# Moving one 1250-row table from gathers to the one-hot path, with a three-slot id ring and a new staging layout

A Trainium2 kernel in raw Bass, reviewed for correctness before it was run.

## The reference

~~~python
import numpy as np
import jax
import jax.numpy as jnp
def _softmax(x, axis=-1):
    return jax.nn.softmax(x, axis=axis)
def _gelu(x):
    return jax.nn.gelu(x, approximate=True)
def _silu(x):
    return jax.nn.silu(x)
def _sigmoid(x):
    return jax.nn.sigmoid(x)
def _layernorm(x, axis=-1, eps=1e-05):
    m = jnp.mean(x, axis=axis, keepdims=True)
    v = jnp.var(x, axis=axis, keepdims=True)
    return (x - m) / jnp.sqrt(v + eps)
def _scatter_add(tgt, idx, src, axis=0):
    return tgt.at[idx].add(src)
def _segment_sum(src, seg, n):
    return jax.ops.segment_sum(src, seg, n)
kernel_name = 'mk_dlrm_tower_d1_rec_r8_432acd'
def setup_inputs(seed: int=0):
    np.random.seed(seed)
    _w = jnp.asarray
    def _rec_inputs():
        import jax
        import jax.numpy as jnp
        _tk = jax.random.key(seed)
        ids = jnp.stack([jax.random.randint(jax.random.fold_in(_tk, 200 + f), (2048,), 0, v, jnp.int32) for f, v in enumerate([12500, 1250, 12500, 1000, 125000, 12500, 1250, 1250, 1250, 1000, 12500, 1250, 1000, 1250, 1000, 1250, 12500, 12500, 1000, 1250, 1000, 1250, 1000, 1250, 1000, 1250])], axis=1)
        tbl_0 = 0.05 * jax.random.normal(jax.random.fold_in(_tk, 500 + 0), (12500, 128), jnp.float32)
        tbl_1 = 0.05 * jax.random.normal(jax.random.fold_in(_tk, 500 + 1), (1250, 128), jnp.float32)
        tbl_2 = 0.05 * jax.random.normal(jax.random.fold_in(_tk, 500 + 2), (12500, 128), jnp.float32)
        tbl_3 = 0.05 * jax.random.normal(jax.random.fold_in(_tk, 500 + 3), (1000, 128), jnp.float32)
        tbl_4 = 0.05 * jax.random.normal(jax.random.fold_in(_tk, 500 + 4), (125000, 128), jnp.float32)
        tbl_5 = 0.05 * jax.random.normal(jax.random.fold_in(_tk, 500 + 5), (12500, 128), jnp.float32)
        tbl_6 = 0.05 * jax.random.normal(jax.random.fold_in(_tk, 500 + 6), (1250, 128), jnp.float32)
        tbl_7 = 0.05 * jax.random.normal(jax.random.fold_in(_tk, 500 + 7), (1250, 128), jnp.float32)
        tbl_8 = 0.05 * jax.random.normal(jax.random.fold_in(_tk, 500 + 8), (1250, 128), jnp.float32)
        tbl_9 = 0.05 * jax.random.normal(jax.random.fold_in(_tk, 500 + 9), (1000, 128), jnp.float32)
        tbl_10 = 0.05 * jax.random.normal(jax.random.fold_in(_tk, 500 + 10), (12500, 128), jnp.float32)
        tbl_11 = 0.05 * jax.random.normal(jax.random.fold_in(_tk, 500 + 11), (1250, 128), jnp.float32)
        tbl_12 = 0.05 * jax.random.normal(jax.random.fold_in(_tk, 500 + 12), (1000, 128), jnp.float32)
        tbl_13 = 0.05 * jax.random.normal(jax.random.fold_in(_tk, 500 + 13), (1250, 128), jnp.float32)
        tbl_14 = 0.05 * jax.random.normal(jax.random.fold_in(_tk, 500 + 14), (1000, 128), jnp.float32)
        tbl_15 = 0.05 * jax.random.normal(jax.random.fold_in(_tk, 500 + 15), (1250, 128), jnp.float32)
        tbl_16 = 0.05 * jax.random.normal(jax.random.fold_in(_tk, 500 + 16), (12500, 128), jnp.float32)
        tbl_17 = 0.05 * jax.random.normal(jax.random.fold_in(_tk, 500 + 17), (12500, 128), jnp.float32)
        tbl_18 = 0.05 * jax.random.normal(jax.random.fold_in(_tk, 500 + 18), (1000, 128), jnp.float32)
        tbl_19 = 0.05 * jax.random.normal(jax.random.fold_in(_tk, 500 + 19), (1250, 128), jnp.float32)
        tbl_20 = 0.05 * jax.random.normal(jax.random.fold_in(_tk, 500 + 20), (1000, 128), jnp.float32)
        tbl_21 = 0.05 * jax.random.normal(jax.random.fold_in(_tk, 500 + 21), (1250, 128), jnp.float32)
        tbl_22 = 0.05 * jax.random.normal(jax.random.fold_in(_tk, 500 + 22), (1000, 128), jnp.float32)
        tbl_23 = 0.05 * jax.random.normal(jax.random.fold_in(_tk, 500 + 23), (1250, 128), jnp.float32)
        tbl_24 = 0.05 * jax.random.normal(jax.random.fold_in(_tk, 500 + 24), (1000, 128), jnp.float32)
        tbl_25 = 0.05 * jax.random.normal(jax.random.fold_in(_tk, 500 + 25), (1250, 128), jnp.float32)
        _rk = jax.random.fold_in(_tk, 7)
        r_dense_output = -0.000520686 + 1.00062 * jax.random.normal(jax.random.fold_in(_rk, 101), (2048, 128), jnp.float32)
        W_top1 = 0.0405887 * jax.random.normal(jax.random.fold_in(_tk, 801), (607, 512), jnp.float32)
        W_top2 = 0.0441942 * jax.random.normal(jax.random.fold_in(_tk, 802), (512, 256), jnp.float32)
        W_top3 = 0.0625 * jax.random.normal(jax.random.fold_in(_tk, 803), (256, 1), jnp.float32)
        b_top1 = jnp.zeros((512,), jnp.float32)
        b_top2 = jnp.zeros((256,), jnp.float32)
        return (r_dense_output, ids, tbl_0, tbl_1, tbl_2, tbl_3, tbl_4, tbl_5, tbl_6, tbl_7, tbl_8, tbl_9, tbl_10, tbl_11, tbl_12, tbl_13, tbl_14, tbl_15, tbl_16, tbl_17, tbl_18, tbl_19, tbl_20, tbl_21, tbl_22, tbl_23, tbl_24, tbl_25, W_top1, b_top1, W_top2, b_top2, W_top3)
    r_dense_output, ids, tbl_0, tbl_1, tbl_2, tbl_3, tbl_4, tbl_5, tbl_6, tbl_7, tbl_8, tbl_9, tbl_10, tbl_11, tbl_12, tbl_13, tbl_14, tbl_15, tbl_16, tbl_17, tbl_18, tbl_19, tbl_20, tbl_21, tbl_22, tbl_23, tbl_24, tbl_25, W_top1, b_top1, W_top2, b_top2, W_top3 = _rec_inputs()
    def _L0_rec_setup():
        import jax, jax.numpy as jnp
        import numpy as np
        B, NUM_SPARSE, D = (2048, 26, 128)
        key = jax.random.key(seed)
        k1, k2 = jax.random.split(key)
        dense_output = jax.random.normal(k1, (B, D), dtype=jnp.float32)
        embeddings = jax.random.normal(k2, (B, NUM_SPARSE, D), dtype=jnp.float32)
        return {'dense_output': dense_output, 'embeddings': embeddings}
    _L0_rec_all = _L0_rec_setup()
    _L0_rec_in = {k: v for k, v in _L0_rec_all.items() if k in ()}
    del _L0_rec_all
    return {'r_dense_output': r_dense_output, 'ids': ids, 'tbl_0': tbl_0, 'tbl_1': tbl_1, 'tbl_2': tbl_2, 'tbl_3': tbl_3, 'tbl_4': tbl_4, 'tbl_5': tbl_5, 'tbl_6': tbl_6, 'tbl_7': tbl_7, 'tbl_8': tbl_8, 'tbl_9': tbl_9, 'tbl_10': tbl_10, 'tbl_11': tbl_11, 'tbl_12': tbl_12, 'tbl_13': tbl_13, 'tbl_14': tbl_14, 'tbl_15': tbl_15, 'tbl_16': tbl_16, 'tbl_17': tbl_17, 'tbl_18': tbl_18, 'tbl_19': tbl_19, 'tbl_20': tbl_20, 'tbl_21': tbl_21, 'tbl_22': tbl_22, 'tbl_23': tbl_23, 'tbl_24': tbl_24, 'tbl_25': tbl_25, 'W_top1': W_top1, 'b_top1': b_top1, 'W_top2': W_top2, 'b_top2': b_top2, 'W_top3': W_top3}
def reference(r_dense_output, ids, tbl_0, tbl_1, tbl_2, tbl_3, tbl_4, tbl_5, tbl_6, tbl_7, tbl_8, tbl_9, tbl_10, tbl_11, tbl_12, tbl_13, tbl_14, tbl_15, tbl_16, tbl_17, tbl_18, tbl_19, tbl_20, tbl_21, tbl_22, tbl_23, tbl_24, tbl_25, W_top1, b_top1, W_top2, b_top2, W_top3):
    import jax
    import jax.numpy as jnp
    def _L0_rec_ref(dense_output, embeddings):
        import jax, jax.numpy as jnp
        import numpy as np
        B, NUM_SPARSE, D = (2048, 26, 128)
        combined = jnp.concatenate([dense_output[:, None, :], embeddings], axis=1)
        interactions = jnp.einsum('bfd,bgd->bfg', combined, combined)
        F = combined.shape[1]
        iu, ju = jnp.triu_indices(F, k=1)
        interactions_flat = interactions[:, iu, ju]
        return jnp.concatenate([dense_output, interactions_flat], axis=1)
    e = jnp.stack([tbl_0[ids[:, 0]], tbl_1[ids[:, 1]], tbl_2[ids[:, 2]], tbl_3[ids[:, 3]], tbl_4[ids[:, 4]], tbl_5[ids[:, 5]], tbl_6[ids[:, 6]], tbl_7[ids[:, 7]], tbl_8[ids[:, 8]], tbl_9[ids[:, 9]], tbl_10[ids[:, 10]], tbl_11[ids[:, 11]], tbl_12[ids[:, 12]], tbl_13[ids[:, 13]], tbl_14[ids[:, 14]], tbl_15[ids[:, 15]], tbl_16[ids[:, 16]], tbl_17[ids[:, 17]], tbl_18[ids[:, 18]], tbl_19[ids[:, 19]], tbl_20[ids[:, 20]], tbl_21[ids[:, 21]], tbl_22[ids[:, 22]], tbl_23[ids[:, 23]], tbl_24[ids[:, 24]], tbl_25[ids[:, 25]]], axis=1)
    z = _L0_rec_ref(r_dense_output, e)
    z = z.reshape(z.shape[0], -1)
    h = jnp.concatenate([z, r_dense_output], axis=1)
    h = jnp.maximum(h @ W_top1 + b_top1, 0.0)
    h = jnp.maximum(h @ W_top2 + b_top2, 0.0)
    y = h @ W_top3
    return y
_drawn_inputs = setup_inputs
def setup_inputs(seed=0):
    import zlib
    import numpy as np
    out = dict(_drawn_inputs(seed))
    spreads = {'b_top1': (0.0, 0.1), 'b_top2': (0.0, 0.1)}
    factors = {}
    for name, (base, spread) in spreads.items():
        noise = np.random.default_rng([zlib.crc32(name.encode()), seed]).standard_normal(out[name].shape)
        drawn = base * np.exp(spread * noise) if base else spread * noise
        out[name] = jnp.asarray(drawn.astype(out[name].dtype))
    for name, factor in factors.items():
        out[name] = (out[name] * factor).astype(out[name].dtype)
    return out
~~~

## The kernel before

This version passed the check below.

~~~python
import concourse.bass as bass
from concourse import mybir
from contextlib import ExitStack
P = 128
D = 128
GROUP = 4
DUO = 2 * P
SUPER = 2 * DUO
HOT_TABLES = ((1000, 8), (1250, 0))
ROWS_P = 125
def dlrm_program(nc, dense_pairs, dense_rows, gather_idx, hot_idx, gathered, small, W1_dense, W1_pairs,
                 b1, W2, b2, w3, out):
    f32, f32r, i32 = mybir.dt.float32, mybir.dt.float32r, mybir.dt.int32
    ALU = mybir.AluOpType
    ACT = mybir.ActivationFunctionType
    batch = out.shape[0]
    DUOS, SUPERS = batch // DUO, batch // SUPER
    NG, NS = len(gathered), len(small)
    F = 1 + NG + NS
    M = F - 1
    LANE = P // GROUP
    MT = P - LANE + M
    H1, H2 = W1_dense.shape[-1], W2.shape[-1]
    M1, M2 = H1 // P, H2 // P
    PARTS = M1 + M2 + 1
    TILES = 2 * DUOS
    T_GROUPS = TILES * NG // 4
    SLOTS = 5
    G_SIZE = 16
    G_FILLS = DUO // GROUP // G_SIZE
    TILE_J = P // GROUP
    TILE_FILLS = TILE_J // G_SIZE
    ET_RING = 3
    RING = 3
    ID_RING = 2
    SPREAD_P = ROWS_P // 16 * 16
    BANKS = 5
    TABLE_K = [table.shape[0] // ROWS_P for table in small]
    TABLE_BASE = [sum(TABLE_K[:t]) for t in range(NS)]
    K_KINDS = sorted(set(TABLE_K))
    ROW_BASE = {k: sum(x for x in K_KINDS if x < k) for k in K_KINDS}
    CHUNK_K = 4
    CHUNK_LIST = []
    for t, k in enumerate(TABLE_K):
        pieces = -(-k // CHUNK_K)
        ends = [k * (i + 1) // pieces for i in range(pieces)]
        CHUNK_LIST += [(t, start, end - start) for start, end in zip([0] + ends, ends)]
    CHUNKS = len(CHUNK_LIST)
    HOT_FILLS = -(-NS // 2)
    FILL_FIRST = [min(c for c in range(CHUNKS) if CHUNK_LIST[c][0] // 2 == i) for i in range(HOT_FILLS)]
    FILL_LAST = [max(c for c in range(CHUNKS) if CHUNK_LIST[c][0] // 2 == i) for i in range(HOT_FILLS)]
    FIRST = -(-2 * NG // 4) * 4
    COLUMNS = [range(1 + 4 * b, min(5 + 4 * b, F)) for b in range(-(-(F - 1) // 4))]
    C_BANKS = len(COLUMNS)
    BLOCKS = [[range(1, 3), range(3, 5)]] + [[c] for c in COLUMNS[1:]]
    KP = 3
    PAIRS = KP * P
    block_base, rows_so_far = {}, 0
    for blocks in BLOCKS:
        for block in blocks:
            block_base[block] = rows_so_far
            rows_so_far += len(block) * (block[-1])
    assert rows_so_far == PAIRS
    def layers(u, piece):
        return ([("C", u, piece, b) for b in range(C_BANKS)] + [("K", u, piece, k) for k in range(KP)] +
                [("part", u, piece, p) for p in range(PARTS)])
    def columns_of(u, piece):
        if u < SUPERS - 1:
            return slice(0, P)
        return slice(0, P - TILE_J) if piece == 0 else slice(P - TILE_J, P)
    HALVES = range(2 * DUOS + 1)
    LAYERS_FROM = {0: 0, 1: C_BANKS + KP + 1, 2: C_BANKS + KP + 3, 3: C_BANKS + KP + 5, 4: C_BANKS + KP + PARTS}
    WEIGHT = {"gram": 3, "hot": 2, "C": 1, "K": 1, "part": 6}
    def spread(steps, among):
        total, passed, placed, mixed = sum(WEIGHT[x[0]] for x in among), 0, 0, []
        for x in among:
            mixed.append(x)
            passed += WEIGHT[x[0]]
            while placed < len(steps) and (placed + 1) * total <= passed * (len(steps) + 1):
                mixed.append(steps[placed])
                placed += 1
        return mixed + steps[placed:]
    def layers_of(h):
        u, quarter = h // 4 - 1, h % 4
        if u < 0 or h >= 4 * SUPERS:
            return layers(SUPERS - 1, 1) if h == 4 * SUPERS else []
        if u == SUPERS - 2:
            first = [0, C_BANKS + KP + 1, C_BANKS + KP + 4, C_BANKS + KP + PARTS, C_BANKS + KP + PARTS]
            own = layers(u, 0)[first[quarter]:first[quarter + 1]]
            return own + (layers(SUPERS - 1, 0)[:-3] if quarter == 3 else [])
        return layers(u, 0)[LAYERS_FROM[quarter]:LAYERS_FROM[quarter + 1]]
    def turns_of(h):
        return [("T", n) for n in range(T_GROUPS) if 4 * n // NG == h]
    def steps_of(h):
        d, late = divmod(h, 2)
        grams = [("gram", (h - 1) // 2, (h - 1) % 2 * TILE_FILLS + i) for i in range(TILE_FILLS)] if h else []
        if h == TILES:
            first, second = layers(SUPERS - 1, 0)[-3:], layers_of(h)
            return (grams[:1] + first[:1] + grams[1:] + first[1:2] + second[:2] + first[2:] + second[2:])
        turns = turns_of(h)
        hots = [("hot", d + late, c) for c in range(CHUNKS)] if d + late < DUOS else []
        if h == 0:
            return hots[:5] + spread(turns, hots[5:])
        hots = hots[:CHUNKS // 2] if late else hots[CHUNKS // 2:]
        steps = []
        for i in range(TILE_FILLS):
            steps += grams[i:i + 1] + hots[i:i + 1]
        after = layers_of(h)
        after = spread(hots[TILE_FILLS:], after) if after else hots[TILE_FILLS:]
        return spread(turns, steps + after)
    STEPS = [step for h in HALVES for step in steps_of(h)]
    def hot_fill(d, c):
        return ("hot", d, FILL_FIRST[CHUNK_LIST[c][0] // 2])
    def place_fills():
        ends = {hot_fill(*step[1:]) if step[0] == "hot" else step: i for i, step in enumerate(STEPS)}
        ended, used, filled, places = [-1] * BANKS, [0] * BANKS, [0] * BANKS, {}
        for i, step in enumerate(STEPS):
            if step[0] == "gram" or (step[0] == "hot" and step[2] not in FILL_FIRST):
                continue
            bank = min(range(BANKS), key=lambda x: ended[x])
            assert ended[bank] < i
            filled[bank] += step[0] != "hot"
            places[step] = (bank, used[bank], filled[bank])
            used[bank] += 1
            ended[bank] = ends[step]
        return places
    PLACE = place_fills()
    def feature_and_tile(n, i):
        return (4 * n + i) % NG, (4 * n + i) // NG
    def gram_number(d, i):
        return d * G_FILLS + i
    def chunk_number(d, c):
        return d * CHUNKS + c
    ctx = ExitStack()
    with ctx:
        def sb(name, shape, dt):
            return ctx.enter_context(nc.sbuf_tensor(name, shape, dt))
        def pb(name, shape, dt):
            return ctx.enter_context(nc.psum_tensor(name, shape, dt))
        def sem(name):
            return ctx.enter_context(nc.semaphore(name))
        def sems(name, n):
            return [sem(f"{name}{i}") for i in range(n)]
        E = sb("E", [P, SLOTS, 4, D], f32)
        ET = sb("ET", [P, ET_RING, TILE_J, GROUP, F], f32)
        tab_hi = sb("tab_hi", [P, sum(TABLE_K), D], f32r)
        tab_lo = sb("tab_lo", [P, sum(TABLE_K), D], f32r)
        one_hot = sb("one_hot", [P, RING, CHUNK_K, DUO], f32r)
        gidx = sb("gidx", [P, TILES * NG], i32)
        oidx = sb("oidx", [P, ID_RING, 2, DUO], i32)
        row_int = sb("row_int", [P, sum(K_KINDS)], i32)
        ident = sb("ident", [P, P], f32)
        S = sb("S", [P, P, F - 1], f32)
        UH = sb("UH", [P, M1 * SUPER], f32)
        U = UH[:, 0:GROUP * PAIRS].rearrange("p (s r) -> p s r", s=GROUP)
        h1 = UH[:, :].rearrange("p (m n) -> p m n", m=M1)
        Zp_hi, Zp_lo = sb("Zp_hi", [P, KP, SUPER], f32r), sb("Zp_lo", [P, KP, SUPER], f32r)
        w1p_hi, w1p_lo = sb("w1p_hi", [P, KP, H1], f32r), sb("w1p_lo", [P, KP, H1], f32r)
        Zd = sb("Zd", [P, SUPER], f32)
        dense = sb("dense", [P, 2, DUO], f32)
        w1d = sb("w1d", [P, H1], f32)
        h2 = sb("h2", [P, M2, SUPER], f32)
        w2 = sb("w2", [P, M1, H2], f32)
        w3s = sb("w3s", [P, M2], f32)
        b1s, b2s = sb("b1s", [P, M1], f32), sb("b2s", [P, M2], f32)
        Y = sb("Y", [P, SUPERS * GROUP], f32)
        Y_last = oidx[0:TILE_J, 0, 0, 0:GROUP].bitcast(f32)
        psB = [pb(f"psB{i}", [P, 512], f32) for i in range(BANKS)]
        psR = pb("psR", [P, 512], f32)
        psG = [pb(f"psG{i}", [P, 512], f32) for i in range(2)]
        staging = [(ET[:, ET_RING - 1].rearrange("p j s f -> p (j s f)"), 3),
                   (S[:, :, :].rearrange("p j f -> p (j f)"), 3), (UH[:, :], 2),
                   (Zp_hi[:, :, :].rearrange("p k n -> p (k n)").bitcast(f32), 1),
                   (Zp_lo[:, :, :].rearrange("p k n -> p (k n)").bitcast(f32), 1)]
        raw_places = [(tile, i) for tile, many in staging for i in range(many)]
        def raw_table(h):
            tile, i = raw_places[h]
            return tile[0:ROWS_P, i * TABLE_K[h] * D:(i + 1) * TABLE_K[h] * D]
        def table_rows(tab, h):
            return tab[0:ROWS_P, TABLE_BASE[h]:TABLE_BASE[h] + TABLE_K[h]].rearrange("p k d -> p (k d)")
        raw_w1p = UH[:, 0:KP * H1].rearrange("p (k n) -> p k n", k=KP)
        raw_w1d = S[:, :, :].rearrange("p j f -> p (j f)")[:, P * (F - 1) - 2 * H1:].rearrange(
            "p (a n) -> p a n", a=2)
        gidx_in = sems("gidx_in", 2)
        dense_in = sems("dense_in", 2)
        Zd_in = sem("Zd_in")
        oidx_in = sems("oidx_in", ID_RING)
        dense_out = sem("dense_out")
        table_in = sems("table_in", NS)
        w1d_in, w1p_in, weights_in = sem("w1d_in"), sem("w1p_in"), sem("weights_in")
        gathered_in = sems("gathered_in", SLOTS)
        Y_out = sem("Y_out")
        zeroed, ident_ready, row_id_ready = sem("zeroed"), sem("ident_ready"), sem("row_id_ready")
        row_int_ready = sem("row_int_ready")
        hi_ready, lo_ready = sem("hi_ready"), sem("lo_ready")
        w1d_ready, w1_hi_ready, w1_lo_ready = sem("w1d_ready"), sem("w1_hi_ready"), sem("w1_lo_ready")
        Zp_hi_ready = sem("Zp_hi_ready")
        bank_full, bank_out = sems("bank_full", BANKS), sems("bank_out", BANKS)
        G_full, G_out = sems("G_full", 2), sems("G_out", 2)
        G_cleared = sem("G_cleared")
        hot_full, hot_used = sems("hot_full", RING), sems("hot_used", RING)
        def wait_count(eng, sem_, count):
            if count > 0:
                eng.wait_ge(sem_, count)
        def wait_full(eng, fill):
            bank, _, filled = PLACE[fill]
            eng.wait_ge(bank_full[bank], filled)
            return psB[bank], bank_out[bank]
        def wait_empty(eng, fill):
            bank, used, _ = PLACE[fill]
            wait_count(eng, bank_out[bank], used)
            return psB[bank], bank_full[bank]
        def wait_out(eng, fill):
            bank, used, _ = PLACE[fill]
            eng.wait_ge(bank_out[bank], used + 1)
        block = ctx.enter_context(nc.Block())
        @block.gpsimd
        def _(pool):
            for k in K_KINDS:
                nc.gpsimd.iota(row_int[:, ROW_BASE[k]:ROW_BASE[k] + k], pattern=[[1, k]], base=0,
                               channel_multiplier=k).then_inc(row_int_ready, 1)
            nc.gpsimd.memset(ident[:, :], 0.0).then_inc(zeroed, 1)
            pool.wait_ge(zeroed, 1)
            nc.gpsimd.affine_select(out=ident[:, :], in_=ident[:, :], compare_op=ALU.not_equal,
                                    fill=1.0, base=0, pattern=[[-1, P]],
                                    channel_multiplier=1).then_inc(ident_ready, 1)
            pool.wait_ge(ident_ready, 1)
            pool.wait_ge(gidx_in[0], 16)
            for n in range(T_GROUPS):
                if n == FIRST // 4:
                    pool.wait_ge(gidx_in[1], 16)
                if n >= SLOTS:
                    wait_full(pool, ("T", n - SLOTS))
                for i in range(4):
                    nc.gpsimd.indirect_dma_start(
                        E[:, n % SLOTS, i, :], None, gathered[feature_and_tile(n, i)[0]],
                        bass.IndirectOffsetOnAxis(ap=gidx[:, 4 * n + i:4 * n + i + 1], axis=0),
                    ).then_inc(gathered_in[n % SLOTS], 16)
        @block.sync
        def _(sp):
            def load_oidx(n):
                d, first = n // HOT_FILLS, n % HOT_FILLS * 2
                many = min(2, NS - first)
                sp.dma_start(oidx[:, n % ID_RING, 0:many].rearrange("p t n -> p (t n)"),
                             hot_idx[d, first * DUO:(first + many) * DUO].partition_broadcast(P)
                             ).then_inc(oidx_in[n % ID_RING], 16)
            def load_dense(d):
                sp.dma_start(dense[:, d % 2], dense_pairs[d]).then_inc(dense_in[d % 2], 16)
            def load_table(h):
                rows = small[h].rearrange("(p k) d -> p (k d)", k=TABLE_K[h])
                for part in (slice(0, SPREAD_P), slice(SPREAD_P, ROWS_P)):
                    sp.dma_start(raw_table(h)[part], rows[part]).then_inc(table_in[h], 16)
            sp.dma_start(gidx[:, 0:FIRST], gather_idx[:, 0:FIRST]).then_inc(gidx_in[0], 16)
            load_oidx(0)
            for h in range(NS):
                load_table(h)
                if h == 2:
                    load_oidx(1)
                    load_dense(0)
            sp.dma_start(gidx[:, FIRST:], gather_idx[:, FIRST:]).then_inc(gidx_in[1], 16)
            load_dense(1)
            def load_weights():
                sp.wait_ge(lo_ready, NS)
                sp.dma_start(raw_w1d, W1_dense.rearrange("a p n -> p a n")).then_inc(w1d_in, 16)
                sp.dma_start(raw_w1p, W1_pairs.rearrange("(k p) n -> p k n", k=KP)).then_inc(w1p_in, 16)
                sp.dma_start(w2[:, :, :], W2.rearrange("(k p) n -> p k n", p=P)).then_inc(weights_in, 16)
                sp.dma_start(b1s[:, :], b1).then_inc(weights_in, 16)
                sp.dma_start(b2s[:, :], b2).then_inc(weights_in, 16)
                sp.dma_start(w3s[:, :], w3).then_inc(weights_in, 16)
                sp.dma_start(Zd[:, :], dense_rows[0]).then_inc(Zd_in, 16)
            for h in HALVES:
                for step in steps_of(h):
                    if step[0] == "hot" and step[2] in FILL_LAST:
                        n = step[1] * HOT_FILLS + FILL_LAST.index(step[2]) + ID_RING
                        if n < DUOS * HOT_FILLS:
                            m = chunk_number(step[1], step[2])
                            sp.wait_ge(hot_full[m % RING], m // RING + 1)
                            load_oidx(n)
                            if n == HOT_FILLS + 1:
                                load_weights()
                    elif step[0] == "gram" and step[2] == G_FILLS - 1 and step[1] + 2 < DUOS:
                        sp.wait_ge(dense_out, step[1] + 1)
                        load_dense(step[1] + 2)
                    elif step[0] == "part" and step[3] == M1 - 1 and step[1] + 1 < SUPERS:
                        wait_full(sp, step)
                        sp.dma_start(Zd[:, :], dense_rows[step[1] + 1]).then_inc(Zd_in, 16)
            rows = out.rearrange("(p c) o -> p (c o)", p=P)
            last = (SUPERS - 1) * GROUP
            wait_out(sp, ("part", SUPERS - 1, 0, PARTS - 1))
            sp.dma_start(rows[:, 0:last], Y[:, 0:last]).then_inc(Y_out, 16)
            sp.dma_start(rows[0:P - TILE_J, last:], Y[0:P - TILE_J, last:]).then_inc(Y_out, 16)
            wait_out(sp, ("part", SUPERS - 1, 1, PARTS - 1))
            sp.dma_start(rows[P - TILE_J:, last:], Y_last).then_inc(Y_out, 16)
            sp.wait_ge(Y_out, 16 * 3)
        @block.tensor
        def _(pe):
            def turn_gathered(n):
                pe.wait_ge(gathered_in[n % SLOTS], 64 * (n // SLOTS + 1))
                bank, full = wait_empty(pe, ("T", n))
                for i in range(4):
                    turned = nc.tensor.transpose(bank[:, i * P:(i + 1) * P],
                                                 E[:, n % SLOTS, i, :], ident[:, :])
                turned.then_inc(full, 1)
            def hot_chunk(d, c):
                m, bank = chunk_number(d, c), psB[PLACE[hot_fill(d, c)][0]]
                t, k0, many = CHUNK_LIST[c]
                if c in FILL_FIRST:
                    wait_empty(pe, hot_fill(d, c))
                if d == 0 and k0 == 0:
                    pe.wait_ge(lo_ready, t + 1)
                pe.wait_ge(hot_full[m % RING], m // RING + 1)
                for i in range(many):
                    for tab in (tab_hi, tab_lo):
                        product = nc.tensor.matmul(
                            bank[:, t % 2 * DUO:(t % 2 + 1) * DUO], tab[0:ROWS_P, TABLE_BASE[t] + k0 + i, :],
                            one_hot[0:ROWS_P, m % RING, i, :],
                            start=(k0 + i == 0 and tab is tab_hi),
                            stop=(k0 + i == TABLE_K[t] - 1 and tab is tab_lo))
                product.then_inc(hot_used[m % RING], 1)
            def wait_ET(tile):
                last = {}
                for fill in ([("T", n) for n in range(tile * NG // 4, ((tile + 1) * NG - 1) // 4 + 1)] +
                             [("hot", tile // 2, c) for c in FILL_FIRST]):
                    bank, used, _ = PLACE[fill]
                    last[bank] = max(last.get(bank, 0), used + 1)
                for bank, count in last.items():
                    pe.wait_ge(bank_out[bank], count)
                pe.wait_ge(dense_out, tile // 2 + 1)
            def gram_fill(d, i):
                g, tile = gram_number(d, i), 2 * d + i // TILE_FILLS
                if i % TILE_FILLS == 0:
                    wait_ET(tile)
                wait_count(pe, G_out[g % 2], g // 2)
                for a in range(G_SIZE):
                    j = i % TILE_FILLS * G_SIZE + a
                    for q in range(GROUP):
                        gram = nc.tensor.matmul(psG[g % 2][q * LANE:q * LANE + M, a * M:(a + 1) * M],
                                                ET[:, tile % ET_RING, j, q, 0:M],
                                                ET[:, tile % ET_RING, j, q, 1:F], start=True, stop=True)
                gram.then_inc(G_full[g % 2], 1)
            def turn_columns(u, piece, b):
                js = columns_of(u, piece)
                n = js.stop - js.start
                if b == 0:
                    for i in (js.stop // G_SIZE - 2, js.stop // G_SIZE - 1):
                        g = gram_number(2 * u, i)
                        pe.wait_ge(G_out[g % 2], g // 2 + 1)
                bank, full = wait_empty(pe, ("C", u, piece, b))
                for i, c in enumerate(COLUMNS[b]):
                    turned = nc.tensor.transpose(bank[0:n, i * P:i * P + MT], S[0:MT, js, c - 1],
                                                 ident[0:MT, 0:MT])
                turned.then_inc(full, 1)
            def turn_pairs(u, piece, kp):
                js = columns_of(u, piece)
                n = js.stop - js.start
                if kp == 0:
                    last = {}
                    for b in range(C_BANKS):
                        bank, used, _ = PLACE["C", u, piece, b]
                        last[bank] = used + 1
                    for bank, count in last.items():
                        pe.wait_ge(bank_out[bank], count)
                bank, full = wait_empty(pe, ("K", u, piece, kp))
                for s in range(GROUP):
                    turned = nc.tensor.transpose(bank[:, s * n:(s + 1) * n],
                                                 U[0:n, s, kp * P:(kp + 1) * P], ident[0:n, 0:n])
                turned.then_inc(full, 1)
            def perceptron_part(u, piece, p):
                bank, full = wait_empty(pe, ("part", u, piece, p))
                js = columns_of(u, piece)
                n = js.stop - js.start
                N = GROUP * n
                def written(other):
                    wait_out(pe, ("part", u, piece, other))
                if p < M1:
                    cols = slice(p * P, (p + 1) * P)
                    if p == 0:
                        pe.wait_ge(Zd_in, 16 * (u + 1))
                    nc.tensor.matmul(bank[:, 0:N], w1d[:, cols],
                                     Zd[:, :].rearrange("p (s j) -> p s j", s=GROUP)[:, :, js],
                                     start=True, stop=False)
                    for kp in range(KP):
                        if p == 0:
                            wait_out(pe, ("K", u, piece, kp))
                        for w, z in ((w1p_hi, Zp_hi), (w1p_hi, Zp_lo), (w1p_lo, Zp_hi)):
                            layer = nc.tensor.matmul(bank[:, 0:N], w[:, kp, cols], z[:, kp, 0:N],
                                                     start=False, stop=(kp == KP - 1 and w is w1p_lo))
                elif p < M1 + M2:
                    cols = slice((p - M1) * P, (p - M1 + 1) * P)
                    for q in range(M1):
                        if p == M1:
                            written(q)
                        layer = nc.tensor.matmul(bank[:, 0:N], w2[:, q, cols], h1[:, q, 0:N],
                                                 start=(q == 0), stop=(q == M1 - 1))
                else:
                    for q in range(M2):
                        written(M1 + q)
                    for s in range(GROUP):
                        for q in range(M2):
                            layer = nc.tensor.matmul(bank[0:n, s:s + 1], h2[:, q, s * n:(s + 1) * n],
                                                     w3s[:, q:q + 1], start=(q == 0), stop=(q == M2 - 1))
                layer.then_inc(full, 1)
            pe.wait_ge(ident_ready, 1)
            for h in HALVES:
                if h == 1:
                    pe.wait_ge(G_cleared, 2)
                if h == 4:
                    pe.wait_ge(weights_in, 16 * 4)
                    pe.wait_ge(w1d_ready, 1)
                    pe.wait_ge(w1_lo_ready, 1)
                for step in steps_of(h):
                    if step[0] == "T":
                        turn_gathered(step[1])
                    elif step[0] == "hot":
                        hot_chunk(step[1], step[2])
                    elif step[0] == "gram":
                        gram_fill(step[1], step[2])
                    elif step[0] == "C":
                        turn_columns(*step[1:])
                    elif step[0] == "K":
                        turn_pairs(*step[1:])
                    elif step[0] == "part":
                        perceptron_part(*step[1:])
        def on_scalar(b):
            return b % 2 == 0
        def copy_out(eng, psum, sbuf):
            return nc.scalar.copy(sbuf, psum) if eng is nc.scalar else nc.vector.tensor_copy(sbuf, psum)
        def gram_rows(d, i):
            j0 = d % 2 * G_FILLS * G_SIZE + i * G_SIZE
            return S[0:MT, j0:j0 + G_SIZE, :]
        def empty_columns(eng, u, piece, b):
            bank, emptied = wait_full(eng, ("C", u, piece, b))
            js = columns_of(u, piece)
            rows = slice(0, js.stop - js.start)
            for block in BLOCKS[b]:
                n, high, base = len(block), block[-1], block_base[block]
                at = block[0] - COLUMNS[b][0]
                turned = bank[rows, at * P:(at + n) * P].rearrange("p (c s f) -> p s c f", c=n, s=GROUP)
                copied = copy_out(eng, turned[:, :, :, 0:high],
                                  U[rows, :, base:base + n * high].rearrange("p s (c f) -> p s c f", c=n))
            copied.then_inc(emptied, 1)
        def empty_part(eng, u, piece, p):
            bank, emptied = wait_full(eng, ("part", u, piece, p))
            js = columns_of(u, piece)
            n = js.stop - js.start
            N = GROUP * n
            if p == PARTS - 1 and js.start:
                done = nc.scalar.copy(Y_last, bank[0:n, 0:GROUP])
            elif p == PARTS - 1:
                done = nc.scalar.copy(Y[0:n, u * GROUP:(u + 1) * GROUP], bank[0:n, 0:GROUP])
            else:
                bias = b1s[:, p:p + 1] if p < M1 else b2s[:, p - M1:p - M1 + 1]
                dst = h1[:, p, 0:N] if p < M1 else h2[:, p - M1, 0:N]
                if eng is nc.scalar:
                    done = nc.scalar.activation(dst, bank[:, 0:N], ACT.Relu, bias=bias)
                else:
                    done = nc.vector.tensor_scalar(dst, bank[:, 0:N], bias, 0.0, ALU.add, ALU.max)
            done.then_inc(emptied, 1)
        @block.scalar
        def _(act):
            def round_table(h):
                act.wait_ge(table_in[h], 32)
                nc.scalar.copy(table_rows(tab_hi, h), raw_table(h)).then_inc(hi_ready, 1)
            def round_W1():
                act.wait_ge(w1p_in, 16)
                nc.scalar.copy(w1p_hi[:, :, :], raw_w1p).then_inc(w1_hi_ready, 1)
            def features(tile, f, n):
                return ET[:, tile % ET_RING].rearrange("p j s f -> p f j s")[:, f:f + n]
            def empty_gathered(n):
                bank, emptied = wait_full(act, ("T", n))
                if 4 * n % (2 * NG) < 4:
                    place_dense(4 * n // (2 * NG))
                for tile in sorted({feature_and_tile(n, i)[1] for i in range(4)}):
                    places = [i for i in range(4) if feature_and_tile(n, i)[1] == tile]
                    i, many = places[0], len(places)
                    copied = nc.scalar.copy(
                        features(tile, 1 + feature_and_tile(n, i)[0], many),
                        bank[:, i * P:(i + many) * P].rearrange("p (f j s) -> p f j s", f=many, s=GROUP))
                copied.then_inc(emptied, 1)
            def place_dense(d):
                act.wait_ge(dense_in[d % 2], 16 * (d // 2 + 1))
                for half in range(2):
                    placed = nc.scalar.copy(ET[:, (2 * d + half) % ET_RING, :, :, 0],
                                            dense[:, d % 2, half * P:(half + 1) * P].rearrange(
                                                "p (j s) -> p j s", s=GROUP))
                placed.then_inc(dense_out, 1)
            def empty_hot(d, c):
                m, bank = chunk_number(d, c), PLACE[hot_fill(d, c)][0]
                act.wait_ge(hot_used[m % RING], m // RING + 1)
                first = CHUNK_LIST[c][0] // 2 * 2
                many = min(2, NS - first)
                for half in range(2):
                    copied = nc.scalar.copy(
                        features(2 * d + half, 1 + NG + first, many),
                        psB[bank][:, 0:many * DUO].rearrange("p (f t j s) -> p t f j s", f=many, t=2, s=GROUP)[:, half])
                copied.then_inc(bank_out[bank], 1)
            def empty_gram(d, i):
                g = gram_number(d, i)
                act.wait_ge(G_full[g % 2], g // 2 + 1)
                nc.scalar.copy(gram_rows(d, i),
                               psG[g % 2][0:MT, 0:G_SIZE * M].rearrange("p (a f) -> p a f", a=G_SIZE)
                               ).then_inc(G_out[g % 2], 1)
            def round_pairs(u, piece, kp):
                bank, _ = wait_full(act, ("K", u, piece, kp))
                js = columns_of(u, piece)
                N = GROUP * (js.stop - js.start)
                nc.scalar.copy(Zp_hi[:, kp, 0:N], bank[:, 0:N]).then_inc(Zp_hi_ready, 1)
            for h in range(2):
                round_table(h)
            rounded_tables = 2
            for h in HALVES:
                if h == 1:
                    act.wait_ge(lo_ready, NS)
                if h == 2:
                    round_W1()
                    act.wait_ge(w1d_ready, 1)
                if h == 4:
                    act.wait_ge(weights_in, 16 * 4)
                    act.wait_ge(w1_lo_ready, 1)
                for step in steps_of(h):
                    if step[0] == "T":
                        empty_gathered(step[1])
                    elif step[0] == "hot":
                        if step[1] == 0 and step[2] % 2 == 0 and rounded_tables < NS:
                            round_table(rounded_tables)
                            rounded_tables += 1
                        if step[2] in FILL_LAST:
                            empty_hot(step[1], step[2])
                    elif step[0] == "gram":
                        empty_gram(step[1], step[2])
                    elif step[0] == "C" and on_scalar(step[3]):
                        empty_columns(nc.scalar, *step[1:])
                    elif step[0] == "K":
                        round_pairs(*step[1:])
                    elif step[0] == "part" and step[3] % 2 == 0:
                        empty_part(nc.scalar, *step[1:])
        @block.vector
        def _(dve):
            def build_one_hot(m):
                d, c = m // CHUNKS, m % CHUNKS
                t, k0, many = CHUNK_LIST[c]
                n = d * HOT_FILLS + t // 2
                if c in FILL_FIRST:
                    dve.wait_ge(oidx_in[n % ID_RING], 16 * (n // ID_RING + 1))
                wait_count(dve, hot_used[m % RING], m // RING)
                row = ROW_BASE[TABLE_K[t]] + k0
                ids = oidx[0:ROWS_P, n % ID_RING, t % 2, :].unsqueeze(1).to_broadcast([ROWS_P, many, DUO])
                rows = psR[0:ROWS_P, row:row + many].unsqueeze(2).to_broadcast([ROWS_P, many, DUO])
                nc.vector.tensor_tensor(one_hot[0:ROWS_P, m % RING, 0:many], ids, rows,
                                        ALU.is_equal).then_inc(hot_full[m % RING], 1)
            def split_table(h):
                dve.wait_ge(hi_ready, h + 1)
                nc.vector.tensor_tensor(table_rows(tab_lo, h), raw_table(h), table_rows(tab_hi, h).bitcast(f32),
                                        ALU.subtract).then_inc(lo_ready, 1)
            def split_W1():
                dve.wait_ge(w1d_in, 16)
                nc.vector.tensor_tensor(w1d[:, :], raw_w1d[:, 0, :], raw_w1d[:, 1, :],
                                        ALU.add).then_inc(w1d_ready, 1)
                dve.wait_ge(w1_hi_ready, 1)
                nc.vector.tensor_tensor(w1p_lo[:, :, :], raw_w1p, w1p_hi[:, :, :].bitcast(f32),
                                        ALU.subtract).then_inc(w1_lo_ready, 1)
            def split_pairs(u, piece, kp):
                bank = PLACE["K", u, piece, kp][0]
                js = columns_of(u, piece)
                N = GROUP * (js.stop - js.start)
                dve.wait_ge(Zp_hi_ready, KP * (u + piece) + kp + 1)
                nc.vector.tensor_tensor(Zp_lo[:, kp, 0:N], psB[bank][:, 0:N], Zp_hi[:, kp, 0:N].bitcast(f32),
                                        ALU.subtract).then_inc(bank_out[bank], 1)
            dve.wait_ge(row_int_ready, len(K_KINDS))
            nc.vector.tensor_copy(psR[:, 0:sum(K_KINDS)], row_int[:, :]).then_inc(row_id_ready, 1)
            dve.wait_ge(row_id_ready, 1)
            for m in range(RING):
                build_one_hot(m)
            split_table(0)
            split_table(1)
            for psum in psG:
                nc.vector.memset(psum[:, :], 0.0).then_inc(G_cleared, 1)
            built_tables = 2
            for h in HALVES:
                if h == 2:
                    split_W1()
                for step in steps_of(h):
                    if step[0] == "hot":
                        if step[1] == 0 and step[2] % 2 == 0 and built_tables < NS:
                            split_table(built_tables)
                            built_tables += 1
                        m = chunk_number(step[1], step[2]) + RING
                        if m < DUOS * CHUNKS:
                            build_one_hot(m)
                    elif step[0] == "C" and not on_scalar(step[3]):
                        empty_columns(nc.vector, *step[1:])
                    elif step[0] == "K":
                        split_pairs(*step[1:])
                    elif step[0] == "part" and step[3] % 2 == 1:
                        empty_part(nc.vector, *step[1:])
_TABLES = 26
def kernel(**inputs):
    import numpy as _np
    import concourse.bacc as _bacc
    from concourse import mybir as _mybir
    from concourse.bass_utils import run_bass_kernel_spmd as _run
    x = {name: _np.asarray(a) for name, a in inputs.items()}
    batch = x["ids"].shape[0]
    small = [t for rows, many in HOT_TABLES
             for t in [t for t in range(_TABLES) if x[f"tbl_{t}"].shape[0] == rows][:many]]
    gathered = [t for t in range(_TABLES) if t not in small]
    supers = batch // SUPER
    duos = 2 * supers
    ids = x["ids"].reshape(2, 2, 32, supers, GROUP, _TABLES).transpose(3, 0, 1, 2, 4, 5)
    ids = ids.reshape(duos, 2, P, _TABLES)
    gather_idx = ids[:, :, :, gathered].transpose(2, 0, 1, 3).reshape(P, duos * len(gathered) * 2)
    hot_idx = ids[:, :, :, small].reshape(duos, DUO, len(small)).transpose(0, 2, 1)
    dense = x["r_dense_output"].reshape(P, supers, GROUP, D)
    dense_rows = dense.transpose(1, 3, 2, 0).reshape(supers, D, SUPER)
    dense_pairs = dense.reshape(2, P // 2, supers, GROUP, D).transpose(2, 0, 4, 1, 3).reshape(duos, D, DUO)
    order = [0] + [1 + t for t in gathered + small]
    F = len(order)
    first = _np.cumsum([0] + [F - 1 - a for a in range(F)])
    W1 = x["W_top1"]
    blocks = [(1, 3), (3, 5)] + [(c, min(c + 4, F)) for c in range(5, F, 4)]
    rows = []
    for low, high in blocks:
        for c in range(low, high):
            for f in range(high - 1):
                a, b = sorted((order[f], order[c]))
                rows.append(W1[128 + int(first[a]) + b - a - 1] if f < c else _np.zeros_like(W1[0]))
    arrays = {
        "dense_pairs": dense_pairs,
        "dense_rows": dense_rows,
        "gather_idx": gather_idx,
        "hot_idx": hot_idx.reshape(duos, len(small) * DUO),
        "W1_dense": _np.stack([W1[:128], W1[-128:]]),
        "W1_pairs": _np.stack(rows),
        "b1": x["b_top1"].reshape(-1, 128).T,
        "W2": x["W_top2"],
        "b2": x["b_top2"].reshape(-1, 128).T,
        "w3": x["W_top3"].reshape(-1, 128).T,
    }
    for t in range(_TABLES):
        arrays[f"tbl_{t}"] = x[f"tbl_{t}"]
    arrays = {name: _np.ascontiguousarray(a) for name, a in arrays.items()}
    nc = _bacc.Bacc("TRN2", target_bir_lowering=False, num_devices=1)
    aps = {name: nc.dram_tensor(name, a.shape, _mybir.dt.from_np(a.dtype), kind="ExternalInput").ap()
           for name, a in arrays.items()}
    out = nc.dram_tensor("out", (batch, 1), _mybir.dt.float32, kind="ExternalOutput").ap()
    dlrm_program(nc, aps["dense_pairs"], aps["dense_rows"], aps["gather_idx"], aps["hot_idx"],
                 [aps[f"tbl_{t}"] for t in gathered], [aps[f"tbl_{t}"] for t in small],
                 aps["W1_dense"], aps["W1_pairs"], aps["b1"], aps["W2"], aps["b2"], aps["w3"], out)
    result = _run(nc, [arrays], core_ids=[0])
    return result.results[0]["out"]
~~~

## The change

One of the 1250-row tables joins the eight 1000-row tables that are looked up by one-hot matmuls, so the GpSimd queue issues one indirect gather fewer per tile. The ring of broadcast ids grows from two slots to three, so that index loads can run further ahead of the Vector engine. The raw tables are staged in memory that is idle at the start: the last ET slot, `UH`, `S` and `w2`. The 1250-row table exactly fills the tail of `S`.

~~~diff
--- before.py
+++ after.py
@@ -5,9 +5,9 @@
 D = 128
 GROUP = 4
 DUO = 2 * P
 SUPER = 2 * DUO
-HOT_TABLES = ((1000, 8), (1250, 0))
+HOT_TABLES = ((1000, 8), (1250, 1))
 ROWS_P = 125
 def dlrm_program(nc, dense_pairs, dense_rows, gather_idx, hot_idx, gathered, small, W1_dense, W1_pairs,
                  b1, W2, b2, w3, out):
     f32, f32r, i32 = mybir.dt.float32, mybir.dt.float32r, mybir.dt.int32
@@ -31,9 +31,9 @@
     TILE_J = P // GROUP
     TILE_FILLS = TILE_J // G_SIZE
     ET_RING = 3
     RING = 3
-    ID_RING = 2
+    ID_RING = 3
     SPREAD_P = ROWS_P // 16 * 16
     BANKS = 5
     TABLE_K = [table.shape[0] // ROWS_P for table in small]
     TABLE_BASE = [sum(TABLE_K[:t]) for t in range(NS)]
@@ -167,13 +167,12 @@
         Y_last = oidx[0:TILE_J, 0, 0, 0:GROUP].bitcast(f32)
         psB = [pb(f"psB{i}", [P, 512], f32) for i in range(BANKS)]
         psR = pb("psR", [P, 512], f32)
         psG = [pb(f"psG{i}", [P, 512], f32) for i in range(2)]
-        staging = [(ET[:, ET_RING - 1].rearrange("p j s f -> p (j s f)"), 3),
-                   (S[:, :, :].rearrange("p j f -> p (j f)"), 3), (UH[:, :], 2),
-                   (Zp_hi[:, :, :].rearrange("p k n -> p (k n)").bitcast(f32), 1),
-                   (Zp_lo[:, :, :].rearrange("p k n -> p (k n)").bitcast(f32), 1)]
-        raw_places = [(tile, i) for tile, many in staging for i in range(many)]
+        raw_ET = ET[:, ET_RING - 1].rearrange("p j s f -> p (j s f)")
+        raw_S, raw_w2 = S[:, :, :].rearrange("p j f -> p (j f)"), w2[:, :, :].rearrange("p k n -> p (k n)")
+        raw_places = [(raw_ET, 0), (raw_ET, 1), (raw_ET, 2), (UH, 0), (UH, 1),
+                      (raw_S, 0), (raw_S, 1), (raw_w2, 0), (raw_S[:, 2 * TABLE_K[0] * D:], 0)]
         def raw_table(h):
             tile, i = raw_places[h]
             return tile[0:ROWS_P, i * TABLE_K[h] * D:(i + 1) * TABLE_K[h] * D]
         def table_rows(tab, h):
~~~

## The check

The check is the build for the chip, then a run in the instruction-level simulator with its race detector on. The run must end, and the outputs must be finite and agree with the reference within bounds. The ways it can end:

A. it passes
B. a data race: two accesses to the same memory (SBUF, PSUM or DRAM) that nothing orders, a PSUM bank conflict among them
C. a semaphore race: a wait that different increments can meet, or an increment or clear that is not ordered with a wait and can change what the wait sees
D. deadlock or hang: instructions wait on each other for ever, whether the build finds the cycle, the simulator stops, or the run times out
E. NaN or inf turns up in an output or on the way
F. wrong values: finite, but they differ from the reference by more than the check allows
G. a read of memory that was never written or still holds another tile's data, or an access out of bounds
H. the build refuses the kernel: no space, an operand or instruction that the hardware rules do not allow, or a check of the builder such as low-precision accumulation
I. the chip stops the program with an error

## The review, before the run

**New constants.** NS = 9, NG = 17, F = 27 and `TABLE_K` = eight 8s and one 10. The last table has chunks (8,0,3), (8,3,3) and (8,6,4). So CHUNKS = 19, HOT_FILLS = 5, FILL_FIRST = [0,4,8,12,16] and FILL_LAST = [3,7,11,15,18].

**Least trusted: the id ring on the sync queue.** The prologue issues `load_oidx(0)`, and `load_oidx(1)` after table 2. Every later load uses `n = step[1] * HOT_FILLS + FILL_LAST.index(step[2]) + ID_RING`.
- With ID_RING = 2 the first loop load was n = 2, so the sequence 0, 1, 2, … had no gap.
- With ID_RING = 3 the first loop load is n = 3. The prologue was not extended, so n = 2 is never loaded.

The consumer follows. Fill 2 of duo 0 starts at chunk 8. `build_one_hot(8)` executes `dve.wait_ge(oidx_in[n % ID_RING], 16 * (n // ID_RING + 1))`, which is `oidx_in[2] >= 16`.

The first load into slot 2 is n = 5. SP issues it at step ("hot", 0, 11), after `sp.wait_ge(hot_full[m % RING], m // RING + 1)` with m = 11, which is `hot_full[2] >= 4`. That needs chunks 2, 5, 8 and 11 built. Vector builds in order and is stopped at chunk 8, so only chunks 2 and 5 have counted.

SP waits for Vector and Vector waits for SP. Loads 3 and 4 go to slots 0 and 1 and cannot help. TensorE then stops at chunk 8 on `hot_full[2] >= 3`, ScalarE stops behind it, and GpSimd stops on a bank that is never filled. All of this lies in half 0. Since Vector never passes the wait, no unwritten ids are read.

**Checked and found safe**
- SBUF: about 208,100 bytes per partition (before: about 195,840). The Trainium skill's SBUF page gives roughly 208 KiB usable, or 212,992 bytes, so it fits with under 5 KiB to spare.
- Staging sizes: three 1024-float tables fit in 3456 floats of ET, two in `UH`'s 2048, and one exactly fills `w2`. `S` holds 2 × 1024 + 1280 = 3328, exactly its size.
- Staging reuse: `load_weights` starts with `sp.wait_ge(lo_ready, NS)`, before `S`, `UH` and `w2` are overwritten. ScalarE waits on the same count at h = 1, before it writes `S` or ET slot 2. Group T 8 straddles tiles 1 and 2, but it lies in h = 1, after that wait.
- Table rounding: two tables up front, then one per even chunk, so table 8 is split at chunk 12. TensorE needs it at chunk 16.
- `place_dense`: with 2·NG = 34 the test `< 4` hits once per duo, at n = 0, 9, 17, 26, …, always in h = 2d. Grams of the tiles that held those ET slots were drained in earlier halves.
- Late hot chunks: nine chunks run in h = 2d−1. Both gram steps precede chunk 3, so ET slots are free before `empty_hot`.
- PSUM: hot fill 2 now spans two halves. Only one hot fill is open at a time, so `assert ended[bank] < i` holds with five banks. Each table's accumulation finishes before the next start flag in its bank.
- Row ids: `ROW_BASE` = {8: 0, 10: 8} and `row_int_ready` is awaited at 2 for two iotas. `p*10 + k` matches the `(p k)` layout.
- Odd last fill: `many = 1` is used consistently in the load and in `empty_hot`.
- Numerics of the hi/lo split are unchanged.

**Chances:** A 2%, B 1%, C 1%, D 92%, E 0.5%, F 0.5%, G 1%, H 2%, I 0%.

Forecast: D

## The result

The version deadlocked.

~~~text
DeadlockException: Deadlock detected!
simulate(): machine quiescent with 52 timeline(s) still parked — deadlock:
  core 0 I-1159: parked on DeviceAcquire { device: Engine { engine: PE, component: WAIT_STAGE }, role: OTHER, parts: DeviceParts { mask: 65535, mode: 0 } }
  core 0 I-1159: parked on SemWait { wait: SyncWait { sync_type: semaphore, id: 154, ant_name: Some("hot_full2"), wait_mode: sem_ge_imm, wait_value: Some(3), wait_reg: None }, receive_overhead_ns: 29 }
  core 0 I-1160: parked on DeviceAcquire { device: Engine { engine: PE, component: WAIT_STAGE }, role: OTHER, parts: DeviceParts { mask: 65535, mode: 0 } }
  core 0 I-1161: parked on DeviceAcquire { device: Engine { engine: PE, component: WAIT_STAGE }, role: OTHER, parts: DeviceParts { mask: 65535, mode: 0 } }
  core 0 I-1162: parked on DeviceAcquire { device: Engine { engine: PE, component: WAIT_STAGE }, role: OTHER, parts: DeviceParts { mask: 65535, mode: 0 } }
  core 0 I-1163: parked on DeviceAcquire { device: Engine { engine: PE, component: WAIT_STAGE }, role: OTHER, parts: DeviceParts { mask: 65535, mode: 0 } }
  core 0 I-1164: parked on DeviceAcquire { device: Engine { engine: PE, component: WAIT_STAGE }, role: OTHER, parts: DeviceParts { mask: 65535, mode: 0 } }
  core 0 I-1165: parked on DeviceAcquire { device: Engine { engine: PE, component: WAIT_STAGE }, role: OTHER, parts: DeviceParts { mask: 65535, mode: 0 } }
  core 0 I-1166: parked on DeviceAcquire { device: Engine { engine: PE, component: WAIT_STAGE }, role: OTHER, parts: DeviceParts { mask: 65535, mode: 0 } }
  core 0 I-1178: parked on Device
~~~

## The repair

A later version passed the same check. Against the failing version:

~~~diff
--- before.py
+++ after.py
@@ -256,6 +256,8 @@
                 if h == 2:
                     load_oidx(1)
                     load_dense(0)
+            for n in range(2, ID_RING):
+                load_oidx(n)
             sp.dma_start(gidx[:, FIRST:], gather_idx[:, FIRST:]).then_inc(gidx_in[1], 16)
             load_dense(1)
             def load_weights():
~~~

## Why

The change set `ID_RING` from 2 to 3 and left the sync queue's opening loads as they were. Before the loop, SP still issues only `load_oidx(0)` and, after table 2, `load_oidx(1)`. Inside the loop the index is `n = step[1] * HOT_FILLS + FILL_LAST.index(step[2]) + ID_RING`. The first loop load is therefore n = 3, where it used to be n = 2. Load 2 is never issued.

With nine small tables, `FILL_FIRST` is [0, 4, 8, 12, 16] and `FILL_LAST` is [3, 7, 11, 15, 18]. The stall follows in code order:

- **Vector.** It builds chunks 0 to 2 up front, then chunk c + 3 at hot step c. At step 5 it comes to chunk 8, the first of fill 2, and runs `dve.wait_ge(oidx_in[n % ID_RING], 16 * (n // ID_RING + 1))`, which is `oidx_in[2]` at 16. Nothing earlier on SP raised that semaphore.
- **SP.** Its loads n = 3 and n = 4, at chunks 3 and 7, go to slots 0 and 1. The first load into slot 2 is n = 5, at chunk 11. In SP's code it stands after `sp.wait_ge(hot_full[m % RING], m // RING + 1)`, which for m = 11 is `hot_full[2]` at 4. That needs chunks 2, 5, 8 and 11.

In Vector's order, chunks 8 and 11 both come after the wait where Vector stands. Vector waits for SP's load 5, and SP waits for Vector's chunk 11. Neither can move.

TensorE shows it in the message. The second line for I-1159 is parked on `hot_full2` with `wait_value: Some(3)`. Only m = 8 gives m % 3 = 2 and m // 3 + 1 = 3, so this is chunk 8 of duo 0.

The message also closes the other explanation. TensorE passed chunk 7, so Vector had built it and next came to chunk 8. The only other wait in that build is `hot_used[2]` at 2, which needs chunks 2 and 5, and both precede chunk 8 on TensorE. That leaves `oidx_in[2]`.

The repair adds `for n in range(2, ID_RING):` and `load_oidx(n)` after the table loads and before the loop. Load 2 now fills slot 2 and raises `oidx_in[2]` to 16. Load 5 later raises it to 32, which is the count that fill 5 waits for. The prologue now issues loads 0 to `ID_RING` - 1 and the loop goes on from `ID_RING`.

This is a cure: the missing ids are really loaded, and no wait was lowered. Raising the semaphore without a load would have let Vector compare against ids that were never loaded.

The repair leaves the ninth table, the staging layout in `UH`, `S` and `w2`, and the SBUF sizes alone. The version with them passed, so they are not the fault. Going back to `ID_RING = 2` should also close the gap (not run).

The printed message breaks off at I-1178, whose engine cannot be read; the full entries before it are TensorE's. The lines for SP, Vector, ScalarE and GpSimd are not visible, so where those engines stand comes from the code.

## On a chip

A chip would hang too, because the program contains no reachable load that raises `oidx_in[2]`, and no timing changes that. The Trainium skill's page on debugging hangs lists an unsatisfiable set of semaphore waits as a cause of kernel-level hangs; the hang on a chip itself was not run.

## The review in hindsight

The review was right. The deciding step was to list the load numbers that are really issued: "With ID_RING = 3 the first loop load is n = 3. The prologue was not extended, so n = 2 is never loaded."

It then checked whether a later load into the same slot could rescue the wait. Load 5 would have met the count of 16 with ids of the wrong fill, and Vector would have gone on with them. By showing that load 5 stands behind `hot_full[2] >= 4`, and that Vector is stopped before chunk 8, it showed that load 5 is never issued.

It also predicted that TensorE would stop at chunk 8 on `hot_full[2] >= 3`, which is the wait in the tool's message. Its findings on staging, SBUF space and PSUM agree with the later version, which kept those parts and passed. The stops it gives for ScalarE and GpSimd follow from the code but cannot be read from the shortened message.

## What to carry to other kernels

When a ring's depth changes, list the load numbers that the prologue and the loop issue and check that they run 0, 1, 2, … without a gap. A loop offset written with the depth constant moves by itself, while a prologue with literal indices does not. For a missing load, find the next load into the same slot and see whether its issue stands behind the stalled consumer. If it does, and nothing else raises that semaphore, the wait is not met; if it does not, the consumer can go on with another fill's data, and where the counts are cumulative, as here, the last wait on that slot still comes up one load short.
